# A change to a kernel

A Trainium2 kernel in Tile for eight cores. Each change is traced through the code before it is run; then its result is given, and at the end why.

## The inputs

From the reference program:

~~~python
kernel_name = 'mk_adaln_ffn_d2_seqx_r8_6ee376'
~~~

The reference program's inputs, by name, type and shape, before any split over the cores:

~~~text
x: bfloat16 [32, 128, 128]
fside_BxS_0: bfloat16 [32, 128]
cond_1024: bfloat16 [32, 128]
L0_cond_coeffs: bfloat16 [3, 3, 3]
L0_ffn_Wg: bfloat16 [128, 8]
L0_ffn_bg: bfloat16 [8]
L0_ffn_W1: bfloat16 [8, 128, 256]
L0_ffn_b1: bfloat16 [8, 256]
L0_ffn_W2: bfloat16 [8, 256, 128]
L0_ffn_b2: bfloat16 [8, 128]
L1_cond_Wx: bfloat16 [128, 128]
L1_cond_Wh: bfloat16 [128, 128]
L1_cond_b: bfloat16 [128]
L1_ffn_ln_scale: bfloat16 [128]
L1_ffn_ln_bias: bfloat16 [128]
L1_ffn_gate_w: bfloat16 [8, 128]
L1_ffn_Wg: bfloat16 [8, 128, 256]
L1_ffn_Wu: bfloat16 [8, 128, 256]
L1_ffn_Wd: bfloat16 [8, 256, 128]
L1_ffn_sWg: bfloat16 [128, 256]
L1_ffn_sWu: bfloat16 [128, 256]
L1_ffn_sWd: bfloat16 [256, 128]
~~~

## The kernel

This version passes the check below.

~~~python
import numpy as np
import ml_dtypes
from concourse import bass, mybir
F32 = mybir.dt.float32
BF = mybir.dt.bfloat16
FP16 = mybir.dt.float16
AF = mybir.ActivationFunctionType
OP = mybir.AluOpType
AX = mybir.AxisListType
E = 8
D = 128
NB = 32
W = 2 * NB
SWEEPS = 5
TOL = 2.0 ** -9
POOL_I = ((), (4, 6))
def input_shard_spec():
    b = ("core_a", "core_b", "hbm")
    return {
        "x": (b, None, None),
        "fside_BxS_0": (b, None),
        "cond_1024": (b, None),
    }
def _bc(ap, n):
    return ap.unsqueeze(len(ap.shape)).to_broadcast(list(ap.shape) + [n])
def _top2_gates(nc, pool, pre, lg, inv_t, eps, gt, w):
    v = nc.vector
    t3 = lambda n: pool.tile([128, 2, E], F32, name=pre + n)
    t2 = lambda n: pool.tile([128, 2], F32, name=pre + n)
    z, s2, rd = t2("z"), t2("s2"), t2("rd")
    mx, d, th, sel, den, ex, es = (t3(n) for n in "mx d th sel den ex es".split())
    for r in range(2):
        v.max(out=mx[:, r, :], in_=lg[:, r, :])
    yield
    w.tensor_tensor(d[:], lg, _bc(mx[:, :, 0], E), OP.subtract)
    yield
    v.tensor_tensor(sel[:], lg, _bc(mx[:, :, 1], E), OP.is_ge)
    yield
    nc.scalar.activation(th[:], d[:], AF.Tanh, scale=0.5 * inv_t)
    yield
    v.tensor_scalar(den[:], th[:], -1.0, 1.0, OP.mult, OP.add)
    yield
    v.reciprocal(den[:], den[:])
    w.tensor_scalar(ex[:], th[:], 1.0, None, OP.add)
    yield
    w.tensor_tensor(ex[:], ex[:], den[:], OP.mult)
    yield
    w.tensor_tensor(es[:], ex[:], sel[:], OP.mult)
    yield
    v.tensor_reduce(z[:], ex[:], AX.X, OP.add)
    v.tensor_reduce(s2[:], es[:], AX.X, OP.add)
    yield
    v.scalar_tensor_tensor(rd[:], z[:], float(eps), s2[:], OP.mult, OP.add)
    yield
    v.reciprocal(rd[:], rd[:])
    yield
    w.tensor_tensor(gt, es[:], _bc(rd[:], E), OP.mult)
    yield
def kernel(tc, ins, outs):
    nc = tc.nc
    out = outs[0]
    v, s, pe, g = nc.vector, nc.scalar, nc.tensor, nc.gpsimd
    const_np = np.zeros((128, 152), ml_dtypes.bfloat16)
    const_np[:, :128] = np.eye(128)
    mask_np = np.zeros((128, 12), np.float32)
    for n in range(4):
        for a in range(3):
            for b in range(3):
                r = n * 9 + a * 3 + b
                mask_np[r, 0:4] = (a >= 1, a == 0, a == 2, a != 2)
                mask_np[r, 4:8] = (b >= 1, b == 0, b == 2, b != 2)
                mask_np[r, 8 + n] = 1
    const_np[:, 128:152] = mask_np.view(ml_dtypes.bfloat16)
    const_d = nc.inline_tensor(const_np, "constbf")
    with tc.sbuf_pool(name="const", bufs=1) as cp, tc.sbuf_pool(name="work", bufs=1) as wp, \
            tc.sbuf_pool(name="rot", bufs=3) as rp, tc.psum_pool(name="ps", bufs=1) as pp:
        def bank(i, shape=(128, 512), dt=F32, name="bk"):
            return pp.tile(list(shape), dt, name=name, tag=f"k{i}", bufs=1)
        s.preload_act_table(AF.Gelu)
        f, c = ins["fside_BxS_0"], ins["cond_1024"]
        FC = [cp.tile([36, 128], BF, name=f"FC{i}") for i in range(2)]
        nc.sync.dma_start(out=FC[1][:], in_=c[:, :].unsqueeze(1).to_broadcast([4, 9, 128]))
        CT = cp.tile([128, 152], BF, name="CT")
        nc.scalar.dma_start(out=CT[:], in_=const_d[:])
        nc.sync.dma_start(out=FC[0][:], in_=f[:, :].unsqueeze(1).to_broadcast([4, 9, 128]))
        I = CT[:, 0:128]
        mk = CT[0:36, 128:152].bitcast(F32)
        cf = cp.tile([36, 3], BF, name="cf")
        nc.gpsimd.dma_start(
            out=cf[:], in_=ins["L0_cond_coeffs"][:, :, :].rearrange("a b c -> (a b) c").unsqueeze(0).to_broadcast([4, 9, 3])
        )
        X = [cp.tile([128, 2, D], BF, name=f"X{h}") for h in range(2)]
        xv_ = [ins["x"][2 * h:2 * h + 2, :, :].flatten().rearrange("(p r d) -> p r d", p=128, r=2) for h in range(2)]
        Wx = cp.tile([128, 128], BF, name="Wx")
        Wh = cp.tile([128, 128], BF, name="Wh")
        nc.scalar.dma_start(out=X[0][:], in_=xv_[0])
        nc.scalar.dma_start(out=Wx[:], in_=ins["L1_cond_Wx"][:, :])
        dz = cp.tile([128, 512], BF, name="dz")
        v.memset(dz[:], 0.0)
        bpad = cp.tile([128, 128], BF, name="bpad")
        v.memset(bpad[:], 0.0)
        bgp = cp.tile([128, 2, E], BF, name="bgp")
        v.memset(bgp[:], 0.0)
        nc.gpsimd.dma_start(out=bpad[0:1, :], in_=ins["L1_cond_b"][:].unsqueeze(0))
        nc.gpsimd.dma_start(out=X[1][:], in_=xv_[1])
        W1 = cp.tile([128, E, 256], BF, name="W1")
        W2 = cp.tile([128, E, 2, D], BF, name="W2")
        w1v = ins["L0_ffn_W1"][:, :, :].rearrange("e d h -> d e h")
        w2v = ins["L0_ffn_W2"][:, :, :].rearrange("e (p c) d -> p e c d", c=2)
        b1r = cp.tile([8, 256], BF, name="b1r")
        b2r = cp.tile([8, D], BF, name="b2r")
        nc.sync.dma_start(out=Wh[:], in_=ins["L1_cond_Wh"][:, :])
        nc.sync.dma_start(out=W1[:, 0:4, :], in_=w1v[:, 0:4, :])
        nc.sync.dma_start(out=b1r[:], in_=ins["L0_ffn_b1"][:, :])
        nc.sync.dma_start(out=W2[:, 0:4], in_=w2v[:, 0:4])
        nc.sync.dma_start(out=W1[:, 4:8, :], in_=w1v[:, 4:8, :])
        nc.sync.dma_start(out=W2[:, 4:8], in_=w2v[:, 4:8])
        nc.sync.dma_start(out=b2r[:], in_=ins["L0_ffn_b2"][:, :])
        Wg0 = cp.tile([128, E], BF, name="Wg0")
        nc.gpsimd.dma_start(out=Wg0[:], in_=ins["L0_ffn_Wg"][:, :])
        nc.gpsimd.dma_start(out=bgp[0:1, :, :], in_=ins["L0_ffn_bg"][:].unsqueeze(0).to_broadcast([2, E]).unsqueeze(0))
        hc4 = cp.tile([4, 128], BF, name="hc4")
        nc.gpsimd.dma_start(out=hc4[:], in_=c[:, :])
        gwr = cp.tile([8, 128], BF, name="gwr")
        nc.gpsimd.dma_start(out=gwr[:], in_=ins["L1_ffn_gate_w"][:, :])
        lnr = cp.tile([2, 128], BF, name="lnr")
        nc.gpsimd.dma_start(out=lnr[0:1, :], in_=ins["L1_ffn_ln_scale"][:].unsqueeze(0))
        nc.gpsimd.dma_start(out=lnr[1:2, :], in_=ins["L1_ffn_ln_bias"][:].unsqueeze(0))
        Wg = cp.tile([128, 9, 256], BF, name="Wg")
        Wu = cp.tile([128, 9, 256], BF, name="Wu")
        Wd = cp.tile([128, 9, 2, D], BF, name="Wd")
        nc.gpsimd.dma_start(out=Wg[:, 8, :], in_=ins["L1_ffn_sWg"][:, :])
        nc.gpsimd.dma_start(out=Wu[:, 8, :], in_=ins["L1_ffn_sWu"][:, :])
        nc.gpsimd.dma_start(out=Wd[:, 8], in_=ins["L1_ffn_sWd"][:, :].rearrange("(p c) d -> p c d", c=2))
        nc.gpsimd.dma_start(out=Wg[:, 0:8, :], in_=ins["L1_ffn_Wg"][:, :, :].rearrange("e d h -> d e h"))
        nc.gpsimd.dma_start(out=Wu[:, 0:8, :], in_=ins["L1_ffn_Wu"][:, :, :].rearrange("e d h -> d e h"))
        nc.gpsimd.dma_start(out=Wd[:, 0:8], in_=ins["L1_ffn_Wd"][:, :, :].rearrange("e (p c) d -> p e c d", c=2))
        e0 = cp.tile([128, 128], BF, name="e0")
        v.memset(e0[:], 0.0)
        v.memset(e0[0:1, :], 1.0)
        ones16 = cp.tile([128, 256], BF, name="ones16")
        v.memset(ones16[:], 1.0)
        one1 = cp.tile([128, 1], F32, name="one1")
        v.memset(one1[:], 1.0 / 128)
        mh = cp.tile([128, 2], F32, name="mh")
        g.memset(mh[:], -0.5)
        m128 = cp.tile([128, 128], F32, name="m128")
        g.memset(m128[:], 1.0 / 128)
        F36 = cp.tile([36, 3, 128], BF, name="F36")
        G36 = cp.tile([36, 2, 256], BF, name="G36")
        b1T = cp.tile([128, 2, 8], F32, name="b1T")
        h0T = cp.tile([128, 4], FP16, name="h0T")
        class Half:
            pass
        a, b = Half(), Half()
        for h, z in enumerate((a, b)):
            z.h = h
            z.xT = cp.tile([128, 256], BF, name=f"xT{h}")
            z.dW = cp.tile([128, 256], BF, name=f"dW{h}")
            z.gt0 = cp.tile([128, 2, E], F32, name=f"gtA{h}")
            z.gt1 = cp.tile([128, 2, E], F32, name=f"gtB{h}")
            z.yT = cp.tile([128, 256], BF, name=f"yT{h}")
            z.xp = cp.tile([128, 256], FP16, name=f"xp{h}")
            z.H = cp.tile([128, 256], FP16, name=f"H{h}")
            z.ends = [cp.tile([128, 2, NB + 1], FP16, name=f"end{h}{i}") for i in range(2)]
            z.mine = cp.tile([128, 2, D], BF, name=f"mine{h}")
            z.yp, z.u, z.hh, z.oe, z.pr = None, {}, {}, {}, {}
        y1 = [wp.tile([36, 128], BF, name=f"y1{i}") for i in range(2)]
        y2 = [wp.tile([36, 128], BF, name=f"y2{i}") for i in range(2)]
        def warm(n, k=0):
            wz = bank(k, name="wz")
            for _ in range(n):
                pe.matmul(wz[:], dz[:, 0:128], dz[:], start=True, stop=True)
        def powers():
            s.activation(y1[0][:], FC[0][:], AF.Identity, scale=mk[:, 0:1], bias=mk[:, 1:2])
            s.activation(y2[0][:], FC[0][:], AF.Identity, scale=mk[:, 2:3], bias=mk[:, 3:4])
            v.tensor_scalar(y1[1][:], FC[1][:], mk[:, 4:5], mk[:, 5:6], OP.mult, OP.add)
            v.tensor_scalar(y2[1][:], FC[1][:], mk[:, 6:7], mk[:, 7:8], OP.mult, OP.add)
            gtab(0)
            gtab(1)
            for i in (2, 1, 0):
                v.scalar_tensor_tensor(F36[:, i, :], y1[0][:], cf[:, i:i + 1], y2[0][:], OP.mult, OP.mult)
        def gtab(n):
            gv = G36[:, n // 2].rearrange("p (c n q) -> p n c q", c=2, n=2)[:, n % 2]
            v.scalar_tensor_tensor(gv, y1[1][:].rearrange("p (q c) -> p c q", c=2), mk[:, 8 + n:9 + n],
                                   y2[1][:].rearrange("p (q c) -> p c q", c=2), OP.mult, OP.mult)
        def transp(z):
            wps = bank((1, 4)[z.h], (128, 256), BF, name="wps")
            for r in range(2):
                pe.transpose(wps[:, r * 128:(r + 1) * 128], X[z.h][:, r, :], I)
            s.copy(z.xT[:], wps[:])
        def cond(z):
            h = z.h
            P01 = bank(6, (128, 2, 256), name="P01")
            P2 = bank(5, (128, 256), name="P2")
            for i in (2, 1, 0):
                pe.matmul(P2[:] if i == 2 else P01[:, i, :], F36[:, i, :], G36[:, h, :], start=True, stop=True)
            yield
            ta = wp.tile([128, 256], F32, name=f"ta{h}")
            v.tensor_tensor(ta[:], z.xT[:], P2[:], OP.mult)
            yield
            v.tensor_tensor(ta[:], ta[:], P01[:, 1, :], OP.add)
            yield
            v.tensor_tensor(ta[:], ta[:], z.xT[:], OP.mult)
            yield
            v.tensor_tensor(z.dW[:], ta[:], P01[:, 0, :], OP.add)
            yield
        def router0(z):
            h = z.h
            lp = bank((7, 6)[z.h], (128, 2, E), name="lp")
            pe.matmul(lp[:].rearrange("p r e -> p (r e)"), e0[:], bgp[:].rearrange("p r e -> p (r e)"), start=True,
                      stop=False, skip_group_check=True)
            for r in range(2):
                pe.matmul(lp[:, r, :], z.dW[:, r * 128:(r + 1) * 128], Wg0[:], start=False, stop=r == 1,
                          skip_group_check=True)
            lg = wp.tile([128, 2, E], F32, name=f"lg{h}")
            v.tensor_copy(lg[:], lp[:])
            yield
            yield from _top2_gates(nc, wp, f"a{h}", lg[:], 1.0 / 5.0, 1e-9, z.gt0[:], v)
            z.gb = wp.tile([128, 2, E], BF, name=f"gb0{h}")
            v.tensor_copy(z.gb[:], z.gt0[:])
            yield
        def gates_t(z):
            gTp = bank((5, 6)[z.h], (8, 256), name="gTp")
            for r in range(2):
                pe.matmul(gTp[:, r * 128:(r + 1) * 128], z.gb[:, r, :], I, start=True, stop=True)
            z.gT = wp.tile([8, 256], BF, name=f"gT{z.h}")
            v.tensor_copy(z.gT[:], gTp[:])
        def up0(z, e):
            z.u[e] = bank(e % 2, (128, 2, 256), name="u")
            z.hh[e] = rp.tile([128, 2, 256], BF, name="h0", tag="h0", bufs=5)
            for cc in range(2):
                pe.matmul(z.u[e][:, cc, :], W1[:, e, cc::2], z.dW[:], start=True, stop=True)
        def gelu0(z, e, cc):
            s.activation(z.hh[e][:, cc, :], z.u[e][:, cc, :], AF.Gelu, bias=b1T[:, cc, e:e + 1])
        def down0(z, e):
            if e >= 6:
                z.oe[e] = bank(((3, 4), (2, 3))[z.h][e - 6], (128, 2, D), name="oe")
                dst = z.oe[e]
            else:
                if e % 2 == 0:
                    z.oe[e] = bank(((3, 4, 2), (2, 3, 4))[z.h][e // 2], (128, 2, 2, D), name="oe")
                dst = z.oe[e - e % 2][:, e % 2]
            hh = z.hh.pop(e)
            for r in range(2):
                for cc in range(2):
                    pe.matmul(dst[:, r, :], hh[:, cc, r * 128:(r + 1) * 128], W2[:, e, cc, :],
                              start=cc == 0, stop=cc == 1)
        def prod0(z, e):
            n = 1 if e >= 6 else 2
            z.pr[e] = rp.tile([128, n, 2, D], BF, name="pr", tag="pr")
            gv_ = z.gt0[:, :, e:e + n].rearrange("p r e -> p e r")
            src = z.oe.pop(e)[:]
            v.tensor_tensor(z.pr[e][:], src.unsqueeze(1) if n == 1 else src, _bc(gv_, D), OP.mult)
        def accum0(z, e):
            if z.yp is None:
                z.yp = bank(7, (128, 256), name="yp")
            pr = z.pr.pop(e)
            for k in range(1 if e >= 6 else 2):
                for r in range(2):
                    pe.matmul(z.yp[:, r * 128:(r + 1) * 128], pr[:, k, r, :], I, start=e + k + r == 0, stop=False,
                              skip_group_check=True)
        def experts0(z):
            up0(z, 0)
            yield
            for e in range(E):
                gelu0(z, e, 0)
                if e + 1 < E:
                    up0(z, e + 1)
                else:
                    up0(b, 0)
                if e == 6:
                    gates_t(z)
                    accum0(z, 0)
                if e == 7:
                    down0(z, 6)
                    prod0(z, 6)
                    accum0(z, 2)
                yield
                gelu0(z, e, 1)
                z.u.pop(e)
                if 0 < e < 7:
                    down0(z, e - 1)
                if e in (3, 4, 6):
                    prod0(z, {3: 0, 4: 2, 6: 4}[e])
                if e == 7:
                    down0(z, 7)
                    prod0(z, 7)
                yield
        def tail0(z):
            accum0(z, 4)
            yield
            pe.matmul(z.yp[:], b2r[:], z.gT[:], start=False, stop=False, skip_group_check=True)
            accum0(z, 6)
            yield
            z.ps = sweep_bank(z, False, 5 + z.h)
            yield
            accum0(z, 7)
            yv, pv = classes(z.yT[:]), classes(z.yp[:])
            for ch in range(2):
                (s.copy if z.h and ch else v.tensor_copy)(yv[:, ch], pv[:, ch])
            yield
            for ch in range(2):
                pe.matmul(z.ps[:, 2 * ch:2 * ch + 2], Wx[:], yv[:, ch], start=False, stop=False, skip_group_check=True)
            yield
            xp = bank(6 if z.h == 0 else 1, (128, 256), name="xp")
            pe.matmul(xp[:], Wx[:], z.xT[:], start=True, stop=False)
            pe.matmul(xp[:], bpad[:], ones16[:], start=False, stop=False)
            pe.matmul(xp[:], Wx[:], z.yT[:], start=False, stop=True)
            v.tensor_scalar(z.xp[:], xp[:], 60000.0, -60000.0, OP.min, OP.max)
            yield
        def classes(ap):
            return ap.rearrange("p (c n q ch) -> p ch c n q", c=2, n=2, ch=2)
        def sweep_bank(z, stop, k):
            ps = bank(k, (128, 8, 2, NB), name="step")
            xv = classes(z.xT[:])
            for ch in range(2):
                pe.matmul(ps[:, 2 * ch:2 * ch + 2], Wx[:], xv[:, ch], start=ch == 0, stop=False, skip_group_check=True)
            pe.matmul(ps[:, 0:4], bpad[:], ones16[:], start=False, stop=stop, skip_group_check=True)
            return ps
        def cls(ap, k):
            return ap.rearrange("p (c n q ch) -> p c ch n q", c=2, n=2, ch=2)[:, k % 2, k // 2]
        def steps(z, ps, prev, last, end, mid=None):
            for k in range(4):
                if prev is not None:
                    pe.matmul(ps[:, k], Wh[:], prev, start=False, stop=True, skip_group_check=True)
                if last:
                    dst = cls(z.H[:], k)
                elif k == 3:
                    dst = end[:, :, 1:1 + NB]
                else:
                    st = rp.tile([128, 2, NB], FP16, name="st", tag=f"st{z.h}")
                    dst = st[:]
                if k == 3 and mid:
                    mid()
                s.activation(dst, ps[:, k], AF.Tanh)
                prev = dst
                yield
        def guess(z):
            yield from steps(z, sweep_bank(z, True, 2 + z.h), None, False, z.ends[1])
        def fill(z, ps):
            xv = classes(z.xp[:])
            for ch in range(2):
                pe.matmul(ps[:, 2 * ch:2 * ch + 2], I, xv[:, ch], start=ch == 0, stop=False, skip_group_check=True)
        def rnn(z):
            for w in range(SWEEPS):
                h0, h1 = (slice(4 * q, 4 * q + 4) for q in (w % 2, 1 - w % 2))
                yield from steps(z, z.ps[:, h0], z.ends[(w + 1) % 2][:, :, 0:NB], w == SWEEPS - 1, z.ends[w % 2],
                                 (lambda: fill(z, z.ps[:, h1])) if w < SWEEPS - 1 else None)
        def verify(zs):
            d = wp.tile([128, 2, 2, NB - 1], F32, name="vd")
            cn = wp.tile([128, 2], F32, name="vc")
            for z in zs:
                v.tensor_tensor(d[:, z.h], cls(z.H[:], 3)[:, :, 0:NB - 1], z.ends[SWEEPS % 2][:, :, 1:NB], OP.subtract)
                v.tensor_reduce(cn[:, z.h:z.h + 1], d[:, z.h].rearrange("p n q -> p (n q)"), AX.X, OP.max,
                                apply_absolute_value=True)
                v.tensor_scalar(cn[:, z.h:z.h + 1], cn[:, z.h:z.h + 1], TOL, None, OP.is_le)
                yield
            vp = b.rl[0:1, 20:21]
            for z in zs:
                pe.matmul(vp, cn[:, z.h:z.h + 1], m128[:, 0:1], start=False, stop=z.h == 1, skip_group_check=True)
            bad = wp.tile([1, 1], mybir.dt.int32, name="bad")
            v.tensor_scalar(bad[:], vp, 2.0, None, OP.is_lt)
            a.flag = nc.values_load(bad[:], skip_runtime_bounds_check_because="only compared with 0")
            yield
        def redo(zs, k):
            wg, wu = (t[:].rearrange("p e (j c) -> p c e j", c=2) for t in (Wg, Wu))
            flat = lambda ap: ap.rearrange("p a j -> p (a j)")
            with tc.If(a.flag != 0):
                for z in zs:
                    st = z.ends[SWEEPS % 2]
                    with tc.For_i(0, NB, 1):
                        ps = bank(k, (128, 8, 2, NB), name="step")
                        fill(z, ps)
                        prev = st[:, :, 0:NB]
                        for q in range(4):
                            pe.matmul(ps[:, q], Wh[:], prev, start=False, stop=True, skip_group_check=True)
                            prev = cls(z.H[:], q)
                            s.activation(prev, ps[:, q], AF.Tanh)
                        v.tensor_copy(st[:, :, 1:1 + NB], prev)
                    fgt = wp.tile([128, 2, 9], F32, name=f"fw{z.h}")
                    drain(router1(z, k, v, fgt[:, :, 0:E], "f"))
                    v.memset(fgt[:, :, E:E + 1], 1.0 - z.h)
                    sa = wp.tile([128, 2, D], F32, name=f"fa{z.h}")
                    yb = bank(k, (128, 2, D), name="fy")
                    for r in range(2):
                        pe.matmul(yb[:, r, :], z.yT[:, r * 128:(r + 1) * 128], I, start=True, stop=True)
                    v.tensor_copy(sa[:], yb[:])
                    fg = wp.tile([128, 2, 256], BF, name=f"fg{z.h}")
                    ft = wp.tile([128, 2, 256], BF, name=f"ft{z.h}")
                    with tc.For_i(0, 9, 1) as e:
                        gp = bank(k, (128, 2, 256), name="fgp")
                        for cc in range(2):
                            pe.matmul(gp[:, cc, :], flat(wg[:, cc, bass.ds(e, 1), :]), z.H[:], start=True, stop=True)
                        s.activation(fg[:], gp[:], AF.Silu)
                        up = bank(k, (128, 2, 256), name="fup")
                        for cc in range(2):
                            pe.matmul(up[:, cc, :], flat(wu[:, cc, bass.ds(e, 1), :]), z.H[:], start=True, stop=True)
                        v.tensor_tensor(ft[:], fg[:], up[:], OP.mult)
                        po = bank(k, (128, 2, D), name="fo")
                        for r in range(2):
                            for cc in range(2):
                                pe.matmul(po[:, r, :], ft[:, cc, r * 128:(r + 1) * 128],
                                          flat(Wd[:, bass.ds(e, 1), cc, :]), start=cc == 0, stop=cc == 1)
                        for r in range(2):
                            v.scalar_tensor_tensor(sa[:, r, :], po[:, r, :], fgt[:, r, bass.ds(e, 1)], sa[:, r, :],
                                                   OP.mult, OP.add)
                    if z.h == 0:
                        v.tensor_tensor(z.mine[:], sa[:], X[0][:], OP.add)
                        continue
                    hi, lo = fg[:, 0, :], fg[:, 1, :]
                    sv = sa[:].rearrange("p r d -> p (r d)")
                    v.tensor_copy(hi, sv)
                    v.tensor_tensor(lo, sv, hi, OP.subtract)
                    accf = z.acc[:].rearrange("p r d -> p (r d)")
                    pe.matmul(accf, I, hi, start=True, stop=False, skip_group_check=True)
                    pe.matmul(accf, I, lo, start=False, stop=False, skip_group_check=True)
                    v.memset(Wd[:, 0:E], 0.0)
        def consts1():
            cps = bank(0, name="cps")
            gwp, lnp = cps[:, 0:8], cps[:, 8:10]
            pe.matmul(gwp, gwr[:], I[0:8, 0:8], start=True, stop=True)
            pe.matmul(lnp, lnr[:], I[0:2, 0:2], start=True, stop=True)
            gw = cp.tile([128, 8], F32, name="gw")
            v.tensor_copy(gw[:], gwp)
            ln = cp.tile([128, 2], F32, name="ln")
            v.tensor_copy(ln[:], lnp)
            gs = cp.tile([128, 8], F32, name="gs")
            v.tensor_scalar(gs[:], gw[:], ln[:, 0:1], None, OP.mult)
            lnb = cp.tile([128, 128], F32, name="lnb")
            v.tensor_copy(lnb[:], ln[:, 1:2].to_broadcast([128, 128]))
            yield
            cps = bank(4, name="cps")
            mean_p, cb_p = cps[:, 16:24], cps[:, 24:32]
            pe.matmul(mean_p, m128[:], gs[:], start=True, stop=True)
            yield
            pe.matmul(cb_p, lnb[:], gw[:], start=True, stop=True)
            gc = cp.tile([128, 8], F32, name="gc")
            v.tensor_tensor(gc[:], gs[:], mean_p, OP.subtract)
            v.tensor_copy(Rt[:, 0:8], gc[:])
            v.tensor_tensor(Rt[:, 9:17], gc[:], Rt[:, 0:8], OP.subtract)
            v.memset(Rt[:, 8:9], 1.0 / 128)
            v.tensor_copy(cb[:], cb_p)
            yield
        Rt = cp.tile([128, 17], BF, name="Rt")
        cb = cp.tile([128, 8], F32, name="cb")
        def router1(z, k, w, gt, pre=""):
            h = f"{pre}{z.h}"
            hsq = wp.tile([128, 256], F32, name=f"hsq{h}")
            v.tensor_tensor(hsq[:], z.H[:], z.H[:], OP.mult)
            yield
            bk = z.rl = bank(k, (128, 32), name="rl")
            rl = bk[:, 0:20].rearrange("p (r x) -> p r x", r=2)
            for r in range(2):
                cs = slice(r * 128, (r + 1) * 128)
                pe.matmul(rl[:, r, 0:9], z.H[:, cs], Rt[:, 0:9], start=r == 0, stop=False, skip_group_check=True)
                pe.matmul(rl[:, r, 0:8], z.H[:, cs], Rt[:, 9:17], start=False, stop=False, skip_group_check=True)
                pe.matmul(rl[:, r, 9:10], hsq[:, cs], one1[:], start=False, stop=r == 1, skip_group_check=True)
            yield
            rs = wp.tile([128, 2, 10], F32, name=f"rs{h}")
            s.copy(rs[:], rl)
            var = wp.tile([128, 2], F32, name=f"var{h}")
            w.tensor_tensor(var[:], rs[:, :, 8], rs[:, :, 8], OP.mult)
            yield
            w.tensor_tensor(var[:], rs[:, :, 9], var[:], OP.subtract)
            yield
            w.tensor_scalar(var[:], var[:], 1e-5, None, OP.add)
            yield
            g.tensor_tensor(var[:], var[:], mh[:], OP.pow)
            yield
            lg = wp.tile([128, 2, E], F32, name=f"lgb{h}")
            w.tensor_tensor(lg[:], rs[:, :, 0:8], _bc(var[:], E), OP.mult)
            yield
            w.tensor_tensor(lg[:], lg[:], cb[:].unsqueeze(1).to_broadcast([128, 2, E]), OP.add)
            yield
            yield from _top2_gates(nc, wp, f"b{h}", lg[:], 1.0, 1e-5, gt, w)
        class L1:
            def __init__(self, z):
                self.z, h = z, z.h
                self.order = ([8] + list(range(8)), list(range(8)) + [8])[h]
                self.gb, self.ub = ((0, 2), (2, 0))[h], ((1, 3), (3, 1))[h]
                self.gp, self.up, self.sg, self.t, self.oe = {}, {}, {}, {}, {}
                z.pend, z.acc = {}, None
            def G(self, i):
                p = self.gp[i] = bank(self.gb[i % 2], (128, 2, 256), name="gp")
                for cc in range(2):
                    pe.matmul(p[:, cc, :], Wg[:, self.order[i], cc::2], self.z.H[:], start=True, stop=True)
            def U(self, i):
                p = self.up[i] = bank(self.ub[i % 2], (128, 2, 256), name="up")
                for cc in range(2):
                    pe.matmul(p[:, cc, :], Wu[:, self.order[i], cc::2], self.z.H[:], start=True, stop=True)
            def S(self, i):
                self.sg[i] = rp.tile([128, 2, 256], BF, name="sg", tag="sg")
                s.activation(self.sg[i][:], self.gp.pop(i)[:], AF.Silu)
            def T(self, i):
                t = self.t[i] = rp.tile([128, 2, 256], BF, name="t1", tag="t1", bufs=4)
                if i in POOL_I[self.z.h]:
                    us = rp.tile([128, 2, 256], BF, name="us", tag="us")
                    s.copy(us[:], self.up.pop(i)[:])
                    g.tensor_tensor(t[:], self.sg.pop(i)[:], us[:], OP.mult)
                else:
                    v.tensor_tensor(t[:], self.sg.pop(i)[:], self.up.pop(i)[:], OP.mult)
            def acc(self):
                z = self.z
                z.acc = bank(7 - z.h, (128, 2, D), name="acc")
                for r in range(2):
                    pe.matmul(z.acc[:, r, :], z.yT[:, r * 128:(r + 1) * 128], I, start=r == 0, stop=False,
                              skip_group_check=True)
            def D(self, i):
                e, t = self.order[i], self.t.pop(i)
                if e < 8 and e % 2 == 0:
                    self.oe[e // 2] = bank(4 + e // 2 % 2, (128, 2, 2, D), name="oe1")
                for r in range(2):
                    for cc in range(2):
                        dst = self.z.acc[:, r, :] if e == 8 else self.oe[e // 2][:, e % 2, r, :]
                        pe.matmul(dst, t[:, cc, r * 128:(r + 1) * 128], Wd[:, e, cc, :], start=e < 8 and cc == 0,
                                  stop=e < 8 and cc == 1, skip_group_check=e == 8)
            def P(self, k):
                p = self.z.pend[k] = rp.tile([128, 2, 2, D], BF, name="pr1", tag="pr")
                gv_ = self.z.gt1[:, :, 2 * k:2 * k + 2].rearrange("p r e -> p e r")
                v.tensor_tensor(p[:], self.oe.pop(k)[:], _bc(gv_, D), OP.mult)
            def A(self, k):
                p = self.z.pend.pop(k)
                for q in range(2):
                    pe.matmul(self.z.acc[:].rearrange("p r d -> p (r d)"), I, p[:, q].rearrange("p r d -> p (r d)"),
                              start=False, stop=k == 3 and q == 1, skip_group_check=True)
            def fin(self):
                v.tensor_tensor(self.z.mine[:], self.z.acc[:], X[self.z.h][:], OP.add)
        def ship(z):
            h = z.h
            every = cp.tile([128, 8, 256], BF, name=f"every{h}")
            with tc.collective(replica_groups=[list(range(8))], shared_outs=[every[:]], sems=1) as cc_:
                (recv,) = cc_.sems
                cc_.remote_dma_broadcast_einops(every[:], z.mine[:].rearrange("p r d -> p (r d)"), remote_sem=recv,
                                                repeat="R p f -> S p R f")
                cc_.wait_inc(recv, 16, acquire=[every[:]])
            ov = out[:, :, :].rearrange("(R h n) t d -> h R (n t d)", R=8, h=2)[h].rearrange("R (p f) -> p R f", p=128)
            nc.sync.dma_start(out=ov, in_=every[:])
        def step(gen, n=1):
            ok = True
            for _ in range(n):
                ok = next(gen, 0) is None
            return ok
        def drain(*gens):
            gens = list(gens)
            while gens:
                gens = [q for q in gens if step(q)]
        ET = mybir.EngineType
        with tc.manual_schedule(engines={ET.PE, ET.Activation, ET.DVE}):
            warm(8)
            powers()
            transp(a)
            ca, cb_, ga, gb = cond(a), cond(b), guess(a), guess(b)
            step(ca)
            step(ga)
            transp(b)
            step(ca)
            warm(1)
            gtab(2)
            step(ga)
            step(gb)
            step(ca)
            b1p = bank(1, (128, 2, 8), name="b1p")
            for cc in range(2):
                pe.matmul(b1p[:, cc, :], b1r[:, cc::2], I[0:8, 0:8], start=True, stop=True)
            warm(1)
            step(ga)
            step(gb)
            step(ca)
            warm(1)
            drain(ca)
            v.tensor_copy(b1T[:], b1p[:])
            step(ga)
            step(gb)
            warm(1)
            l0a = experts0(a)
            rt = router0(a)
            step(l0a, 1)
            step(rt, 1)
            step(l0a, 1)
            step(gb)
            gtab(3)
            step(rt, 2)
            h0p = bank(4, (128, 4), name="h0p")
            pe.matmul(h0p[:], hc4[:], I[0:4, 0:4], start=True, stop=True)
            v.tensor_scalar(h0T[:], h0p[:], 60000.0, -60000.0, OP.min, OP.max)
            for z in (a, b):
                for i in range(2):
                    g.tensor_copy(z.ends[i][:, :, 0:1], h0T[:, 2 * z.h:2 * z.h + 2].unsqueeze(2))
            step(l0a, 1)
            step(cb_)
            step(rt, 1)
            step(cb_)
            step(l0a, 1)
            step(rt, 3)
            step(cb_)
            step(rt, 2)
            step(l0a, 1)
            step(cb_)
            drain(rt)
            drain(cb_)
            rtb = router0(b)
            cs = consts1()
            while 6 not in a.u:
                step(l0a)
            step(l0a)
            step(rtb)
            for _ in range(4):
                step(l0a)
                step(rtb, 2)
            ta, tb = tail0(a), tail0(b)
            ra, rb = rnn(a), rnn(b)
            def gl(e):
                gelu0(b, e, 0)
                gelu0(b, e, 1)
                b.u.pop(e)
            up0(b, 1)
            gl(0)
            step(ta)
            step(rtb, 2)
            up0(b, 2)
            step(ta)
            drain(rtb)
            gl(1)
            step(ta)
            gates_t(b)
            step(ta)
            up0(b, 3)
            down0(b, 0)
            gl(2)
            down0(b, 1)
            gl(3)
            step(ta)
            step(ra)
            up0(b, 4)
            step(ta)
            work = {
                (4, 0): (lambda: down0(b, 2), lambda: prod0(b, 0)),
                (4, 1): (lambda: up0(b, 5),),
                (5, 0): (lambda: down0(b, 3), lambda: prod0(b, 2)),
                (5, 1): (lambda: up0(b, 6),),
                (6, 0): (lambda: down0(b, 4),),
                (6, 1): (lambda: up0(b, 7), lambda: accum0(b, 0)),
                (7, 0): (lambda: down0(b, 5), lambda: prod0(b, 4)),
                (7, 1): (lambda: down0(b, 6), lambda: prod0(b, 6), lambda: accum0(b, 2)),
            }
            for e, cc in work:
                gelu0(b, e, cc)
                step(ra)
                for w in work[e, cc]:
                    w()
            s.preload_act_table(AF.Silu)
            down0(b, 7)
            prod0(b, 7)
            step(ra)
            step(tb, 4)
            step(ra)
            step(tb)
            step(rb)
            step(ra)
            step(tb)
            step(cs)
            step(rb)
            step(ra)
            step(cs)
            step(rb)
            step(ra)
            step(rb)
            step(ra)
            step(cs)
            while step(ra):
                step(rb)
                warm(1, 4)
            vf, ra_, rb_ = verify((a, b)), router1(a, 7, g, a.gt1[:]), router1(b, 6, g, b.gt1[:])
            la, lb = L1(a), L1(b)
            step(ra_)
            la.G(0)
            la.U(0)
            step(ra_)
            step(rb)
            step(ra_, 1)
            la.S(0)
            la.G(1)
            la.acc()
            n = 0
            more = True
            while n < 18:
                i, odd = divmod(n, 2)
                if n:
                    more = step(rb)
                    if not odd:
                        la.S(i)
                        if i < 8:
                            la.G(i + 1)
                        la.D(i - 1)
                if odd:
                    la.T(i)
                    if i < 8:
                        la.U(i + 1)
                if n in (9, 13, 17):
                    la.P(n // 4 - 2)
                if n in (12, 16):
                    la.A(n // 4 - 3)
                if n < 11:
                    step(ra_, 2)
                else:
                    drain(ra_)
                n += 1
            drain(rb)
            step(rb_)
            la.D(8)
            la.P(3)
            lb.G(0)
            lb.U(0)
            la.A(2)
            step(vf, 2)
            step(rb_)
            step(vf)
            step(rb_)
            lb.acc()
            la.A(3)
            la.fin()
            redo((a, b), 7)
            ship(a)
            for i in range(9):
                lb.S(i)
                if i < 8:
                    lb.G(i + 1)
                if i:
                    lb.D(i - 1)
                step(rb_, 3)
                lb.T(i)
                if i < 8:
                    lb.U(i + 1)
                if i == 3:
                    drain(rb_)
                    lb.P(0)
                if i in (4, 6, 8):
                    lb.P(i // 2 - 1)
                if i in (4, 6, 8):
                    lb.A(i // 2 - 2)
            lb.D(8)
            lb.A(3)
            lb.fin()
            ship(b)
~~~

## The check

Each version is built for the chip and then run in the instruction-level simulator with its race detector on. The run must end, and the outputs must be finite and agree with the reference within bounds. A version can fail by a data race, a semaphore race, a deadlock, NaN or inf, wrong values, a read of memory that it has not written, or a refusal by the build. The simulator fills memory that was never written with NaN and refuses most reads of bytes that still belong to an earlier tile. Tile gives a tile its slot at its first write; tiles of one tag take their slots in the order in which the code first writes them, while other ready work may be reordered; a deadlock over slots is found when the kernel is built.

## Change 1, to the kernel above

~~~diff
--- before.py
+++ after.py
@@ -33,12 +33,11 @@
         v.max(out=mx[:, r, :], in_=lg[:, r, :])
     yield
     w.tensor_tensor(d[:], lg, _bc(mx[:, :, 0], E), OP.subtract)
-    yield
     v.tensor_tensor(sel[:], lg, _bc(mx[:, :, 1], E), OP.is_ge)
     yield
     nc.scalar.activation(th[:], d[:], AF.Tanh, scale=0.5 * inv_t)
     yield
-    v.tensor_scalar(den[:], th[:], -1.0, 1.0, OP.mult, OP.add)
+    w.tensor_scalar(den[:], th[:], -1.0, 1.0, OP.mult, OP.add)
     yield
     v.reciprocal(den[:], den[:])
     w.tensor_scalar(ex[:], th[:], 1.0, None, OP.add)
@@ -140,8 +139,12 @@
         v.memset(e0[0:1, :], 1.0)
         ones16 = cp.tile([128, 256], BF, name="ones16")
         v.memset(ones16[:], 1.0)
-        one1 = cp.tile([128, 1], F32, name="one1")
+        one1 = cp.tile([128, 1], FP16, name="one1")
         v.memset(one1[:], 1.0 / 128)
+        epst = cp.tile([128, 1], F32, name="epst")
+        v.memset(epst[:], 1e-5)
+        Cm = cp.tile([128, 128], BF, name="Cm")
+        g.tensor_scalar(Cm[:], I, 1.0 / 128, None, OP.subtract)
         mh = cp.tile([128, 2], F32, name="mh")
         g.memset(mh[:], -0.5)
         m128 = cp.tile([128, 128], F32, name="m128")
@@ -216,9 +219,9 @@
             lg = wp.tile([128, 2, E], F32, name=f"lg{h}")
             v.tensor_copy(lg[:], lp[:])
             yield
-            yield from _top2_gates(nc, wp, f"a{h}", lg[:], 1.0 / 5.0, 1e-9, z.gt0[:], v)
+            yield from _top2_gates(nc, wp, f"a{h}", lg[:], 1.0 / 5.0, 1e-9, z.gt0[:], (v, g)[z.h])
             z.gb = wp.tile([128, 2, E], BF, name=f"gb0{h}")
-            v.tensor_copy(z.gb[:], z.gt0[:])
+            (v, g)[z.h].tensor_copy(z.gb[:], z.gt0[:])
             yield
         def gates_t(z):
             gTp = bank((5, 6)[z.h], (8, 256), name="gTp")
@@ -356,7 +359,7 @@
                                 apply_absolute_value=True)
                 v.tensor_scalar(cn[:, z.h:z.h + 1], cn[:, z.h:z.h + 1], TOL, None, OP.is_le)
                 yield
-            vp = b.rl[0:1, 20:21]
+            vp = b.rl[0:1, 300:301]
             for z in zs:
                 pe.matmul(vp, cn[:, z.h:z.h + 1], m128[:, 0:1], start=False, stop=z.h == 1, skip_group_check=True)
             bad = wp.tile([1, 1], mybir.dt.int32, name="bad")
@@ -408,13 +411,11 @@
                     if z.h == 0:
                         v.tensor_tensor(z.mine[:], sa[:], X[0][:], OP.add)
                         continue
-                    hi, lo = fg[:, 0, :], fg[:, 1, :]
+                    hi, lo = fix[:, 0], fix[:, 1]
                     sv = sa[:].rearrange("p r d -> p (r d)")
                     v.tensor_copy(hi, sv)
                     v.tensor_tensor(lo, sv, hi, OP.subtract)
-                    accf = z.acc[:].rearrange("p r d -> p (r d)")
-                    pe.matmul(accf, I, hi, start=True, stop=False, skip_group_check=True)
-                    pe.matmul(accf, I, lo, start=False, stop=False, skip_group_check=True)
+                    v.memset(z.yT[:], 0.0)
                     v.memset(Wd[:, 0:E], 0.0)
         def consts1():
             cps = bank(0, name="cps")
@@ -438,40 +439,38 @@
             gc = cp.tile([128, 8], F32, name="gc")
             v.tensor_tensor(gc[:], gs[:], mean_p, OP.subtract)
             v.tensor_copy(Rt[:, 0:8], gc[:])
-            v.tensor_tensor(Rt[:, 9:17], gc[:], Rt[:, 0:8], OP.subtract)
-            v.memset(Rt[:, 8:9], 1.0 / 128)
+            v.tensor_tensor(Rt[:, 8:16], gc[:], Rt[:, 0:8], OP.subtract)
             v.tensor_copy(cb[:], cb_p)
             yield
-        Rt = cp.tile([128, 17], BF, name="Rt")
+        fix = cp.tile([128, 2, 256], BF, name="fix")
+        g.memset(fix[:], 0.0)
+        Rt = cp.tile([128, 16], BF, name="Rt")
         cb = cp.tile([128, 8], F32, name="cb")
         def router1(z, k, w, gt, pre=""):
             h = f"{pre}{z.h}"
-            hsq = wp.tile([128, 256], F32, name=f"hsq{h}")
-            v.tensor_tensor(hsq[:], z.H[:], z.H[:], OP.mult)
-            yield
-            bk = z.rl = bank(k, (128, 32), name="rl")
-            rl = bk[:, 0:20].rearrange("p (r x) -> p r x", r=2)
+            bk = z.rl = bank(k, name="rl")
+            hc, rl = bk[:, 0:256], bk[:, 256:274].rearrange("p (r x) -> p r x", r=2)
+            pe.matmul(hc, Cm[:], z.H[:], start=True, stop=True, skip_group_check=True)
+            yield
+            sq = wp.tile([128, 256], FP16, name=f"sq{h}")
+            s.activation(sq[:], hc, AF.Square)
+            yield
             for r in range(2):
                 cs = slice(r * 128, (r + 1) * 128)
-                pe.matmul(rl[:, r, 0:9], z.H[:, cs], Rt[:, 0:9], start=r == 0, stop=False, skip_group_check=True)
-                pe.matmul(rl[:, r, 0:8], z.H[:, cs], Rt[:, 9:17], start=False, stop=False, skip_group_check=True)
-                pe.matmul(rl[:, r, 9:10], hsq[:, cs], one1[:], start=False, stop=r == 1, skip_group_check=True)
-            yield
-            rs = wp.tile([128, 2, 10], F32, name=f"rs{h}")
-            s.copy(rs[:], rl)
+                pe.matmul(rl[:, r, 0:8], z.H[:, cs], Rt[:, 0:8], start=False, stop=False, skip_group_check=True)
+                pe.matmul(rl[:, r, 0:8], z.H[:, cs], Rt[:, 8:16], start=False, stop=True, skip_group_check=True)
+            for r in range(2):
+                pe.matmul(rl[:, r, 8:9], sq[:, r * 128:(r + 1) * 128], one1[:], start=False, stop=True,
+                          skip_group_check=True)
+            yield
             var = wp.tile([128, 2], F32, name=f"var{h}")
-            w.tensor_tensor(var[:], rs[:, :, 8], rs[:, :, 8], OP.mult)
-            yield
-            w.tensor_tensor(var[:], rs[:, :, 9], var[:], OP.subtract)
-            yield
-            w.tensor_scalar(var[:], var[:], 1e-5, None, OP.add)
+            s.activation(var[:], rl[:, :, 8], AF.Identity, bias=epst[:])
             yield
             g.tensor_tensor(var[:], var[:], mh[:], OP.pow)
             yield
             lg = wp.tile([128, 2, E], F32, name=f"lgb{h}")
-            w.tensor_tensor(lg[:], rs[:, :, 0:8], _bc(var[:], E), OP.mult)
-            yield
-            w.tensor_tensor(lg[:], lg[:], cb[:].unsqueeze(1).to_broadcast([128, 2, E]), OP.add)
+            for r in range(2):
+                v.scalar_tensor_tensor(lg[:, r, :], rl[:, r, 0:8], var[:, r:r + 1], cb[:], OP.mult, OP.add)
             yield
             yield from _top2_gates(nc, wp, f"b{h}", lg[:], 1.0, 1e-5, gt, w)
         class L1:
@@ -502,9 +501,12 @@
                     v.tensor_tensor(t[:], self.sg.pop(i)[:], self.up.pop(i)[:], OP.mult)
             def acc(self):
                 z = self.z
-                z.acc = bank(7 - z.h, (128, 2, D), name="acc")
+                z.acc = bank(7, (128, 2, D), name="acc")
                 for r in range(2):
                     pe.matmul(z.acc[:, r, :], z.yT[:, r * 128:(r + 1) * 128], I, start=r == 0, stop=False,
+                              skip_group_check=True)
+                for q in range(2 * z.h):
+                    pe.matmul(z.acc[:].rearrange("p r d -> p (r d)"), I, fix[:, q], start=False, stop=False,
                               skip_group_check=True)
             def D(self, i):
                 e, t = self.order[i], self.t.pop(i)
@@ -605,9 +607,11 @@
                 step(l0a)
             step(l0a)
             step(rtb)
-            for _ in range(4):
-                step(l0a)
-                step(rtb, 2)
+            step(l0a)
+            step(rtb)
+            step(l0a)
+            step(rtb)
+            step(l0a, 2)
             ta, tb = tail0(a), tail0(b)
             ra, rb = rnn(a), rnn(b)
             def gl(e):
@@ -617,29 +621,28 @@
             up0(b, 1)
             gl(0)
             step(ta)
+            up0(b, 2)
+            gl(1)
             step(rtb, 2)
-            up0(b, 2)
+            step(ta, 2)
+            down0(b, 0)
+            up0(b, 3)
+            gl(2)
             step(ta)
-            drain(rtb)
-            gl(1)
-            step(ta)
-            gates_t(b)
-            step(ta)
-            up0(b, 3)
-            down0(b, 0)
-            gl(2)
+            step(rtb, 3)
             down0(b, 1)
             gl(3)
             step(ta)
             step(ra)
             up0(b, 4)
             step(ta)
+            step(rtb, 2)
             work = {
-                (4, 0): (lambda: down0(b, 2), lambda: prod0(b, 0)),
+                (4, 0): (lambda: down0(b, 2), lambda: drain(rtb)),
                 (4, 1): (lambda: up0(b, 5),),
-                (5, 0): (lambda: down0(b, 3), lambda: prod0(b, 2)),
-                (5, 1): (lambda: up0(b, 6),),
-                (6, 0): (lambda: down0(b, 4),),
+                (5, 0): (lambda: down0(b, 3), lambda: prod0(b, 0)),
+                (5, 1): (lambda: up0(b, 6), lambda: gates_t(b)),
+                (6, 0): (lambda: down0(b, 4), lambda: prod0(b, 2)),
                 (6, 1): (lambda: up0(b, 7), lambda: accum0(b, 0)),
                 (7, 0): (lambda: down0(b, 5), lambda: prod0(b, 4)),
                 (7, 1): (lambda: down0(b, 6), lambda: prod0(b, 6), lambda: accum0(b, 2)),
@@ -675,37 +678,35 @@
             la, lb = L1(a), L1(b)
             step(ra_)
             la.G(0)
-            la.U(0)
             step(ra_)
             step(rb)
-            step(ra_, 1)
+            la.U(0)
+            step(ra_, 2)
             la.S(0)
+            step(rb)
             la.G(1)
-            la.acc()
-            n = 0
-            more = True
-            while n < 18:
+            step(ra_)
+            for n in range(18):
                 i, odd = divmod(n, 2)
                 if n:
-                    more = step(rb)
-                    if not odd:
-                        la.S(i)
-                        if i < 8:
-                            la.G(i + 1)
-                        la.D(i - 1)
+                    step(rb)
                 if odd:
                     la.T(i)
                     if i < 8:
                         la.U(i + 1)
+                elif n:
+                    la.S(i)
+                    if i < 8:
+                        la.G(i + 1)
+                    la.D(i - 1)
+                else:
+                    la.acc()
                 if n in (9, 13, 17):
                     la.P(n // 4 - 2)
                 if n in (12, 16):
                     la.A(n // 4 - 3)
-                if n < 11:
+                if 0 < n:
                     step(ra_, 2)
-                else:
-                    drain(ra_)
-                n += 1
             drain(rb)
             step(rb_)
             la.D(8)
@@ -717,11 +718,11 @@
             step(rb_)
             step(vf)
             step(rb_)
-            lb.acc()
             la.A(3)
             la.fin()
-            redo((a, b), 7)
+            redo((a, b), 0)
             ship(a)
+            lb.acc()
             for i in range(9):
                 lb.S(i)
                 if i < 8:
~~~

### Trace

1. Hunks in order.
- `_top2_gates`: one yield dropped; `den` moves from `v` to `w`.
- Constants: `one1` becomes FP16; new `epst` (F32), `Cm` (BF, written by `g` from `I`).
- `router0`: the second half uses `g` for `w` and for `gb`.
- `verify`: `vp` moves to column 300 of `b.rl`.
- `redo`: hi/lo go to `fix`, `yT` is cleared, and no matmul into `z.acc` remains.
- `consts1`/`Rt`: 16 columns, no mean column; `fix` is allocated and zeroed.
- `router1`: centred H in PSUM, `Square` on ACT, no `rs` copy, `lg` read from PSUM.
- `acc`: bank 7 for both halves, plus two `fix` matmuls for half b.
- Schedule: `rtb` spread later, `gates_t(b)` at (5,1), `la.acc()` at n=0, `redo` on bank 0, `lb.acc()` after `ship(a)`.

2. `_top2_gates` and gpsimd operands. With `w` = `g`, every operand (`lg`, `mx`, `d`, `th`, `den`, `ex`, `sel`, `es`, `rd`, `gt`, `gb`) is an SBUF tile. `router0` passes its SBUF `lg`, already copied from `lp`, so nothing in PSUM reaches gpsimd. Each lane stays on its own partitions. The merged step writes `d` and `sel` after `mx`, as both need.

3. `Cm`. `g.tensor_scalar(Cm[:], I, 1.0 / 128, None, OP.subtract)` reads `CT`, loaded by an earlier DMA. Values are 127/128 and -1/128, both exact in bf16. `Cm` is symmetric, so `Cm.T @ H` is H minus its mean over the feature partitions. BF weights against FP16 H is the pairing `Wh` already uses with `z.H`.

4. Router arithmetic. |H| is at most 1, so centred values are below 2 and squares below 4, well inside FP16. `sq` times `one1` (1/128, exact) sums in fp32 PSUM to the variance. ACT adds `epst`, written by `v.memset(epst[:], 1e-5)`, and `pow` with -0.5 follows. `lg = rl*var + cb` equals the old two operations. `Rt[:, 0:8]` and `Rt[:, 8:16]` hold the high and low parts of `gc`. The only uses of `one1` are here, and both operands are now FP16. `stt` has one PSUM tensor, one SBUF tensor and an SBUF scalar; the Vector engine may take one PSUM tensor.

5. Written bits in `rl`. Do the `start=False` writes find clear bits? `pe.matmul(hc, ..., start=True)` covers 128 partitions, and the Trainium skill's PSUM page says such a matmul clears the bits of the whole 2 KiB bank on the quadrants written. It then sets columns 0–255. Columns 256–263 are overwritten by the first `Rt` matmul and added to by the second; column 264 is overwritten once. Half r=1 takes 265–273. Column 300 is untouched until `vp`, whose first matmul overwrites and whose second adds. `rb_` step 1 (hc) precedes the third `vf` step in the code, so the clearing comes first. No later start in bank 6 disturbs it.

6. Same-bank traffic: ACT reads `hc` while PE wants to write `rl` or `vp`. Tile serializes two engines on one bank of one tensor, so the collision the PSUM page warns of is kept apart.

7. `rtb` counts. `router0` has 1 + 11 + 1 = 13 steps. Before the b experts: 3 (copy, max, d/sel). Then 2 (th, den), 3 (reciprocal and ex, ex, es), 2 (reduces, rd), and the drain at (4,0) does the reciprocal, `gt0` and `gb`. `prod0(b, 0)` comes at (5,0) and `gates_t(b)` at (5,1), both after. `tb` uses `gT` later. `l0a` still gets five steps after the while loop, as before.

8. Banks in that stretch. `up0(b,2)` on bank 0 follows `gl(0)`; `up0(b,3)` on bank 1 follows `gl(1)`; `up0(b,4)` follows `gl(2)`. `gTp` on bank 6 follows `xp` of half a (ta step 6, read there) and precedes `b.ps`. `down0(b,6)` on bank 2 at (7,1) follows `prod0(b,0)` at (5,0); `down0(b,7)` on bank 3 follows `prod0(b,2)` at (6,0). Tag `pr`, three slots: 0 and 2 live, 0 consumed at (6,1), then 4; at (7,1) 2, 4, 6; 2 is consumed before 7. Tag `h0`, five slots: never more than a few live. None of these waits on later code.

9. `ta` still makes six steps in the same sequence: 1, then 2, 3, then 4, 5, `step(ra)`, 6. `z.ps` exists at step 3, before `step(ra)`; `z.xp` is written at step 6, before the later fill.

10. `la.acc()` against `a.rl`, both tag k7. `ra_` has made 1 + 1 + 2 + 1 = 5 steps: hc, sq, rl, var, pow. The sixth, `lg` from `rl`, is traced at n=1, after acc's first write. Is that a deadlock or a read of replaced bytes? The slot comes at first write, so acc's PE matmul waits for the release of `rl`, which follows all its accessors. The `lg` operation on DVE needs `var` (ACT, then Pool), whose inputs precede acc. Ahead of it on DVE at n=1 is `la.T(0)`, needing `sg[0]` from `la.S(0)` and `up[0]` from `la.U(0)`, both issued before acc. On ACT, `var` and `S(0)` sit before the n=1 tanh, which alone depends on PE work behind acc. POOL work for half a in L1 is none, as `POOL_I[0]` is empty. So `lg` runs, `rl` is released and acc proceeds. No cycle exists if the manual order is kept per engine; how `manual_schedule` treats order across engines is not printed.

11. `ra_` finishes: 17 steps in all, two per n from n=1, so done at n=6, before `P` at n=9. `rb_` has three steps before `redo`, then three per i: 12 more by i=3, then drained before `lb.P(0)`. Good.

12. `redo` on bank 0. The last k0 tile is `gp` of la's i=8, read by `la.S(8)` at n=16. `lb.G(0)` and `lb.U(0)` hold banks 2 and 3; `lb.G(1)` takes bank 0 only after `redo`. Inside, tiles follow each other after their reads.

13. Value paths of `redo`. Not taken: `fix` is zero from `g.memset(fix[:], 0.0)`, so acc is `yT` alone. Taken: `sa` contains `yT` from `fy`; then hi/lo sum to `sa`, `yT` is zeroed, and `Wd[:, 0:E]` cleared. `lb.acc()` follows and yields `sa`; routed experts add zero and the shared expert runs on the corrected H. Either branch is consistent.

14. b's acc on bank 7: `la.fin()` has read a's acc before. Its start at r=0 clears the bank, r=1 overwrites its own columns, and the `fix` matmuls then add.

15. Weighing. Arithmetic, bits, counts and slots hold. The riskiest new access is the `lg` read of `a.rl` after `la.acc()` in the code, closed by `la.T(0)` needing only `la.S(0)` and `la.U(0)`. The forecast is a pass, with deadlock over slot k7 as the leading alternative.

Verdict before the run: it passes the check (chance of passing: 80 in 100).

### Result

The version passed the check.

## Why change 1 passed

A near version deadlocked:

~~~text
concourse.bass_interp.DeadlockException: Deadlock detected!
Tile acc_1002 (needed by I-1003, InstMatmult from kernel.py::506) is waiting for a slot of tag 'k6' of pool 'ps' (bufs=1); all of that tag's slots are held by rl_959.
If the tiles on a line above must be live at the same time, raise bufs= for their tag or give some of them another tag.
Core 0, ins I-1004, InstMatmult from kernel.py::506 deadlocked waiting for instruction I-1003, InstMatmult from kernel.py::506 to start in instruction I-1004
Core 0, ins I-1005, InstMatmult from kernel.py::524 deadlocked waiting for instruction I-1004, InstMatmult from kernel.py::506 to start in instruction I-1005
[cut]
~~~

From that version to this one:

~~~diff
--- before.py
+++ after.py
@@ -412,11 +412,9 @@
                         v.tensor_tensor(z.mine[:], sa[:], X[0][:], OP.add)
                         continue
-                    hi, lo = fg[:, 0, :], fg[:, 1, :]
+                    hi, lo = fix[:, 0], fix[:, 1]
                     sv = sa[:].rearrange("p r d -> p (r d)")
                     v.tensor_copy(hi, sv)
                     v.tensor_tensor(lo, sv, hi, OP.subtract)
-                    accf = z.acc[:].rearrange("p r d -> p (r d)")
-                    pe.matmul(accf, I, hi, start=True, stop=False, skip_group_check=True)
-                    pe.matmul(accf, I, lo, start=False, stop=False, skip_group_check=True)
+                    v.memset(z.yT[:], 0.0)
                     v.memset(Wd[:, 0:E], 0.0)
         def consts1():
@@ -445,4 +443,6 @@
             v.tensor_copy(cb[:], cb_p)
             yield
+        fix = cp.tile([128, 2, 256], BF, name="fix")
+        g.memset(fix[:], 0.0)
         Rt = cp.tile([128, 16], BF, name="Rt")
         cb = cp.tile([128, 8], F32, name="cb")
@@ -502,7 +502,10 @@
             def acc(self):
                 z = self.z
-                z.acc = bank(7 - z.h, (128, 2, D), name="acc")
+                z.acc = bank(7, (128, 2, D), name="acc")
                 for r in range(2):
                     pe.matmul(z.acc[:, r, :], z.yT[:, r * 128:(r + 1) * 128], I, start=r == 0, stop=False,
+                              skip_group_check=True)
+                for q in range(2 * z.h):
+                    pe.matmul(z.acc[:].rearrange("p r d -> p (r d)"), I, fix[:, q], start=False, stop=False,
                               skip_group_check=True)
             def D(self, i):
@@ -716,9 +719,9 @@
             step(vf)
             step(rb_)
-            lb.acc()
             la.A(3)
             la.fin()
-            redo((a, b), 7)
+            redo((a, b), 0)
             ship(a)
+            lb.acc()
             for i in range(9):
                 lb.S(i)
~~~

The riskiest place is half b's router crossing `redo`. Three `rb_` steps run before it (the `hc` matmul, `Square`, the `rl` matmuls). The readers of `rl`, `s.activation(var[:], rl[:, :, 8]` and the `lg` operation, are traced after it, so `b.rl` holds its only k6 slot until then.

The near version put `lb.acc()` on k6 (`7 - z.h`) before `la.A(3)`. The message names that pair: `acc_1002` waits for k6, held by `rl_959`. I-1005, likely of `la.A(3)`, waits behind acc on PE. The rest is read from the code: `la.fin()` needs `la.A(3)`, and `lg` stands behind `la.fin()` on DVE, so `rl` cannot be released.

Here `bank(7, (128, 2, D), name="acc")` asks for k7, and `lb.acc()` stands after `la.fin()`, the last reader of a's acc. `redo` could then no longer write to b's acc, so `fix` and the cleared `yT` carry its correction.

The old kernel kept k6 safe: its third `rb_` step was `s.copy(rs[:], rl)`, and `bad` had read `vp`, so all readers preceded `lb.acc()`. Rule, from message and code: a slot with `bufs=1` returns only after every reader.

On a chip. No chip run of this version is shown, and a pass in the simulator leaves that open.

The trace in hindsight. The forecast was right. Step 14 decided it with "`la.fin()` has read a's acc before", which closes the k7 reuse. Recounted: `router1` has 6 + 11 = 17 yields, 5 taken before `la.acc()`, the rest by n=6; `router0` has 13, the last 3 in the drain at (4,0).

The risk named, `la.acc()` against `a.rl`, is the same kind, but the near failure lay at `b.rl` on k6. No step asked what moving `lb.acc()` avoids or noted that `b.rl` stays live across `redo`.

Step 10 left the treatment of order under `manual_schedule` open as unprinted; the pass settles that no cycle arose there. Whether the run took `redo`'s arm is not shown.

To carry over. When a change moves the last readers of a `bufs=1` PSUM tile later, list every later tile of that tag and check that its first write does not stand ahead, on an in-order engine, of work those readers depend on.
